# A change to a kernel

A Trainium2 kernel in raw Bass. Each change is traced through the code before it is run; then its result is given, and at the end why.

## The inputs

From the reference program:

~~~python
kernel_name = 'mk_adj_resnorm_d1_adj_r2_788ee5'
_drawn_inputs = setup_inputs
def setup_inputs(seed: int=0):
    np.random.seed(seed)
    _w = jnp.asarray
    def _rec_inputs():
        import jax
        import jax.numpy as jnp
        _gk = jax.random.key(seed)
        x = -0.0002422 + 1 * jax.random.normal(jax.random.fold_in(_gk, 1), (32, 256, 512), jnp.float32)
        _a = jax.random.bernoulli(jax.random.fold_in(_gk, 2), 0.0625, (32, 256, 256))
        adj = _a.astype(jnp.int32)
        return (x, adj)
    x, adj = _rec_inputs()
    def _L0_gnn_setup():
        import jax, jax.numpy as jnp
        import numpy as np
        IN_DIM = 512
        OUT_DIM = 512
        BATCH = 128
        NUM_OBJS = 100
        key = jax.random.key(seed)
        k1, k2, k3, k4, k5 = jax.random.split(key, 5)
        stdv = 1.0 / np.sqrt(OUT_DIM)
        feature = jax.random.normal(k1, (BATCH, NUM_OBJS, IN_DIM), dtype=jnp.float32)
        graph = jax.random.randint(k2, (BATCH, NUM_OBJS, NUM_OBJS), 0, 2, dtype=jnp.int32)
        weight = jax.random.uniform(k3, (IN_DIM, OUT_DIM), dtype=jnp.float32, minval=-stdv, maxval=stdv)
        wq = jax.random.uniform(k4, (IN_DIM, OUT_DIM), dtype=jnp.float32, minval=-stdv, maxval=stdv)
        wk = jax.random.uniform(k5, (IN_DIM, OUT_DIM), dtype=jnp.float32, minval=-stdv, maxval=stdv)
        return {'feature': feature, 'graph': graph, 'weight': weight, 'wq': wq, 'wk': wk}
    _L0_gnn_all = _L0_gnn_setup()
    _L0_gnn_in = {k: v for k, v in _L0_gnn_all.items() if k in ('weight', 'wq', 'wk')}
    del _L0_gnn_all
    return {'x': x, 'adj': adj, 'L0_gnn_weight': _L0_gnn_in['weight'], 'L0_gnn_wq': _L0_gnn_in['wq'], 'L0_gnn_wk': _L0_gnn_in['wk']}
def setup_inputs(seed=0):
    import zlib
    import numpy as np
    out = dict(_drawn_inputs(seed))
    spreads = {}
    factors = {}
    for name, (base, spread) in spreads.items():
        noise = np.random.default_rng([zlib.crc32(name.encode()), seed]).standard_normal(out[name].shape)
        drawn = base * np.exp(spread * noise) if base else spread * noise
        out[name] = jnp.asarray(drawn.astype(out[name].dtype))
    for name, factor in factors.items():
        out[name] = (out[name] * factor).astype(out[name].dtype)
    return out
~~~

## The kernel

This version passes the check below. Parts that the changes do not touch are left out, as marked.

~~~python
from contextlib import ExitStack
import concourse.bass as bass
from concourse import mybir
ALU = mybir.AluOpType
ACT = mybir.ActivationFunctionType
F32 = mybir.dt.float32
F32R = mybir.dt.float32r
I32 = mybir.dt.int32
P = 128
EPS = 1e-5
P1, P7, P6, P5, P2, P3, P4 = range(7)
HALVES = 14
DONE = {(P2, 0): 1, (P1, 0): 2, (P1, 1): 3, (P7, 0): 4, (P6, 0): 5, (P6, 1): 6, (P7, 1): 7, (P5, 0): 8,
        (P5, 1): 9, (P2, 1): 10, (P3, 0): 11, (P3, 1): 12, (P4, 0): 13, (P4, 1): 14}
COPIES = 6
SUMS = 3
A11, A12, A21, A22 = range(4)
A_ORDER = (A11, A21, A12, A22)
S1, S2, S3, S4 = range(4)
S_ORDER = (S3, S2, S1, S4)
B11, B12, B21, B22, T1, T2, T3, D4 = range(8)
W_ORDER = (T1, T3, T2, D4)
G_PLACE = {B11: 0, B21: 1, B22: 2, T1: 3, T2: 4, T3: 5, D4: 6}
def gnn_resnorm(nc: bass.Bass, x, x_t, adj_t, w, wq_t, wk_t, out):
    B, N, D = x.shape
    PAIRS = B // 2
    K = D // P
    M = N // P
    R = 2 * M
# ... lines 30 to 35 left out
    with ExitStack() as ctx:
        def sb(name, shape, dt=F32):
            return ctx.enter_context(nc.sbuf_tensor(name, shape, dt))
        def bank(name):
            return ctx.enter_context(nc.psum_tensor(name, [P, 2, N], F32))
        def sem(name):
            return ctx.enter_context(nc.semaphore(name))
# ... lines 43 to 46 left out
        xt = sb("xt", [P, 4, 2, N])
        xs = sb("xs", [P, 4, 2, N])
        a_hi = sb("a_hi", [P, 2, 4, 2, N], F32R)
        a_lo = sb("a_lo", [P, 2, 4, 2, N], F32R)
# ... lines 51 to 54 left out
        parts = sb("parts", [P, 6, 2, N])
# ... lines 56 to 60 left out
        p_hi = sb("p_hi", [P, R, N], F32R)
        p_lo = sb("p_lo", [P, R, N], F32R)
        squares = sb("squares", [P, D])
        g_hi = sb("g_hi", [P, 7, 2, N], F32R)
        g_lo = sb("g_lo", [P, 7, 2, N], F32R)
# ... lines 66 to 69 left out
        var_eps = sb("var_eps", [P, R])
        rstd = sb("rstd", [P, R])
        minus_half = sb("minus_half", [P, R])
        c1, c2, c3, c22, c11, c21 = (parts[:, i] for i in range(6))
        w_raw, wq_raw = xn[:, 1], xn[:, 0]
        wk_raw = parts[:, 0:4].rearrange("q k j n -> q k (j n)")
        g_raw = wk_raw
        wq_hi, wq_lo = t_hi, t_lo
        wk_hi, wk_lo = a_hi[:, 1], a_lo[:, 1]
        def raw_block(raw, b):
            h, j = b // 2, b % 2
            return raw[:, 2 * h:2 * h + 2, j * N:(j + 1) * N]
        def g_sum(b):
            return xn[:, 0, b - T1].rearrange("q (j n) -> q j n", j=2)
        def w_sum(b):
            return raw_block(w_raw, {T1: B11, T2: B22, T3: B12, D4: B21}[b])
        chain = ctx.enter_context(nc.psum_tensor("chain", [P, 2, 2, N], F32))
        bank_y, bank_z = bank("bank_y"), bank("bank_z")
        chain_t, chain_v = chain[:, :, 0], chain[:, :, 1]
# ... lines 89 to 91 left out
        g_bank = s_bank + o_bank
        x0_loaded = [sem(f"x0_loaded{k}") for k in range(4)]
        w_loaded = [sem(f"w_loaded{k}") for k in range(K)]
        wq_loaded, wk_loaded, xt_loaded = sem("wq_loaded"), sem("wk_loaded"), sem("xt_loaded")
        xn_loaded = [sem(f"xn_loaded{s}") for s in range(2)]
        adj_loaded = [sem(f"adj_loaded{s}") for s in range(2)]
        y_stored = [sem(f"y_stored{s}") for s in range(2)]
        w_hi_ready, w_lo_ready = sem("w_hi_ready"), sem("w_lo_ready")
        wt_summed, wt_hi_ready, wt_lo_ready = sem("wt_summed"), sem("wt_hi_ready"), sem("wt_lo_ready")
        qk_hi_ready, qk_lo_ready = sem("qk_hi_ready"), sem("qk_lo_ready")
        g_filled, g_copied, g_hi_ready, g_lo_ready = (
            sem("g_filled"), sem("g_copied"), sem("g_hi_ready"), sem("g_lo_ready"))
        gt_summed, gt_hi_ready, gt_lo_ready = sem("gt_summed"), sem("gt_hi_ready"), sem("gt_lo_ready")
        a_hi_ready, a_lo_ready = sem("a_hi_ready"), sem("a_lo_ready")
        x_summed, s_hi_ready, s_lo_ready = sem("x_summed"), sem("s_hi_ready"), sem("s_lo_ready")
        filled, copied, summed = sem("filled"), sem("copied"), sem("summed")
        t0_filled, t_hi_ready, t_lo_ready = sem("t0_filled"), sem("t_hi_ready"), sem("t_lo_ready")
        v0_filled, v_hi_ready, v_lo_ready = sem("v0_filled"), sem("v_hi_ready"), sem("v_lo_ready")
# ... lines 110 to 115 left out
        def t_matrix(p):
            return 2 * p - 2
        def v_matrix(p):
            return 2 * p - 1
        block = ctx.enter_context(nc.Block())
        @block.sync
        def _(sp):
            def load_xt(p, second=False):
                if not second:
                    sp.wait_ge(x_summed, 4 * p - 4)
                sp.wait_ge(a_lo_ready, 4 * p)
                sp.dma_start(xt[:], x_t[p].rearrange("q (u k n) -> q u k n", u=4, k=2)).then_inc(xt_loaded, 16)
            def load_adj(p, slot):
                sp.dma_start(adj[:, slot], adj_t[p].rearrange("q (r n) -> q r n", r=R)).then_inc(adj_loaded[slot], 16)
            def load_xn(p, slot):
                sp.dma_start(xn[:, slot], x_rows[p]).then_inc(xn_loaded[slot], 16)
            def step(p, slot, stored, more=2):
                if more >= 2:
                    load_xt(p + 2)
                    sp.wait_ge(masked, 2 * p + 2)
                    load_adj(p + 2, slot)
                sp.wait_ge(normed, R * p)
                sp.dma_start(out_rows[p - 1], xn[:, 1 - slot]).then_inc(y_stored[1 - slot], 16)
                if more >= 1:
                    sp.wait_ge(y_stored[1 - slot], 16 * stored)
                    load_xn(p + 1, 1 - slot)
            x0 = x_t[0].rearrange("q (u k n) -> q u k n", u=4, k=2)
            for k, u in enumerate(A_ORDER):
                sp.dma_start(xt[:, u], x0[:, u]).then_inc(x0_loaded[k], 16)
                sp.dma_start(w_raw[:, k], w_rows[:, k]).then_inc(w_loaded[k], 16)
            sp.dma_start(wq_raw, wq_rows).then_inc(wq_loaded, 16)
            sp.dma_start(wk_raw, wk_rows).then_inc(wk_loaded, 16)
            load_xt(1, second=True)
            load_adj(0, 0)
            load_adj(1, 1)
            sp.wait_ge(gt_lo_ready, 4)
            load_xn(0, 0)
            load_xt(2)
            sp.wait_ge(wt_lo_ready, 4)
            load_xn(1, 1)
            sp.wait_ge(masked, 2)
            load_adj(2, 0)
            step(1, 1, 1)
# ... lines 159 to 165 left out
            for r in range(R):
                sp.wait_ge(normed, R * (PAIRS - 1) + r + 1)
                sp.dma_start(out_rows[PAIRS - 1][:, r], xn[:, 1, r]).then_inc(y_stored[1], 16)
            sp.wait_ge(y_stored[0], 16 * (PAIRS // 2))
            sp.wait_ge(y_stored[1], 16 * (PAIRS // 2 - 1 + R))
        @block.tensor
        def _(pe):
            def add_chunk(dst, a, b, first, last, shared=False):
                nc.tensor.matmul(dst, a[0], b[0], start=first, stop=False, skip_group_check=shared)
                nc.tensor.matmul(dst, a[0], b[1], start=False, stop=False, skip_group_check=shared)
                return nc.tensor.matmul(dst, a[1], b[0], start=False, stop=last, skip_group_check=shared)
            LEFT = {P1: A11, P2: A12, P4: A22, P6: S2, P5: S1, P7: S3, P3: S4}
            RIGHT = {P1: B11, P2: B21, P4: D4, P6: T2, P5: T1, P7: T3, P3: B22}
            def opens(i, c):
                return i in (P1, P2) or (i, c) == (P7, 0)
            def closes(i):
                return i in (P2, P3, P4)
            def left_parts(i, slot):
                u = LEFT[i]
                if i in (P1, P2, P4):
                    return a_hi[:, slot, u], a_lo[:, slot, u]
                return s_hi[:, u], s_lo[:, u]
            def t_half(i, c, slot, to):
                xh, xl = left_parts(i, slot)
                b, cols = G_PLACE[RIGHT[i]], slice(c * P, (c + 1) * P)
                for k in range(2):
                    last = add_chunk(to[:, c], (g_hi[:, b, k, cols], g_lo[:, b, k, cols]),
                                     (xh[:, k], xl[:, k]), k == 0 and opens(i, c), k == 1 and closes(i), i != P2)
                last.then_inc(filled, 1)
            def v_half(i, c, slot, to):
                xh, xl = left_parts(i, slot)
                b, rows = RIGHT[i], slice(c * P, (c + 1) * P)
                for k in range(2):
                    last = add_chunk(to[:, c], (xh[:, k, rows], xl[:, k, rows]),
                                     (w_hi[:, b, k], w_lo[:, b, k]), k == 0 and opens(i, c), k == 1 and closes(i), i != P2)
                last.then_inc(filled, 1)
            def copy_taken(m, n):
                pe.wait_ge(copied, COPIES * m + n)
            def sum_taken(m, n):
                pe.wait_ge(summed, SUMS * m + n)
            def x_split(p, n):
                pe.wait_ge(a_lo_ready, 4 * p + n)
            def xs_split(p, n):
                pe.wait_ge(s_lo_ready, 4 * p - 4 + n)
            def fill_t(p, slot, first=False):
                m = t_matrix(p)
                if first:
                    pe.wait_ge(gt_lo_ready, 4)
                else:
                    sum_taken(m - 1, 2)
                x_split(p, 3)
                t_half(P2, 0, slot, bank_z)
                if not first:
                    pe.wait_ge(v_lo_ready, 4 * p - 1)
                t_half(P1, 0, slot, chain_t)
                t_half(P1, 1, slot, chain_t)
                if not first:
                    sum_taken(m - 1, 3)
                xs_split(p, 1)
                t_half(P7, 0, slot, bank_y)
# ... lines 226 to 245 left out
                t_half(P4, 1, slot, bank_y)
            def fill_v(p, slot, first=False):
                m = v_matrix(p)
                if first:
                    pe.wait_ge(wt_lo_ready, 4)
                v_half(P2, 0, slot, bank_z)
                v_half(P1, 0, slot, chain_v)
# ... lines 253 to 271 left out
            def v0_parts(r, k):
                a, rows = (r // M) * 2 + k // 2, slice(r % M * P, (r % M + 1) * P)
                b, kk = k // 2 * 2, k % 2
                return ((a_hi[:, 0, a, kk, rows], a_lo[:, 0, a, kk, rows]),
                        (w_hi[:, b:b + 2, kk], w_lo[:, b:b + 2, kk]))
            def fill_first_v():
                for k in range(K):
                    pe.wait_ge(w_hi_ready, k + 1)
                    for r in range(R - 1):
                        pe.wait_ge(a_hi_ready, 2 * (k // 2) + r // M + 1)
                        left, right = v0_parts(r, k)
                        nc.tensor.matmul(ring[r], left[0], right[0], start=(k == 0), stop=False)
                    pe.wait_ge(w_lo_ready, k + 1)
                    for r in range(R - 1):
                        pe.wait_ge(a_lo_ready, 2 * (k // 2) + r // M + 1)
                        left, right = v0_parts(r, k)
                        nc.tensor.matmul(ring[r], left[0], right[1], start=False, stop=False)
                        last = nc.tensor.matmul(ring[r], left[1], right[0], start=False, stop=(k == K - 1))
                        if k == K - 1:
                            last.then_inc(v0_filled, 1)
            def fill_last_of_first_v():
                for k in range(K):
                    left, right = v0_parts(R - 1, k)
                    last = add_chunk(o_bank[0][:], left, right, k == 0, k == K - 1)
                last.then_inc(v0_filled, 1)
            def g_chunk(j, k):
                half, cols = j // 2, slice(j % 2 * P, (j % 2 + 1) * P)
                return add_chunk(g_bank[j][:], (wq_hi[:, k, half, cols], wq_lo[:, k, half, cols]),
                                 (wk_hi[:, k], wk_lo[:, k]), k == 0, k == K - 1)
            def fill_g():
                for k in range(K):
                    pe.wait_ge(qk_lo_ready, 2 * k + 2)
                    for j in range(2):
                        last = g_chunk(j, k)
                        if k == K - 1:
                            last.then_inc(g_filled, 1)
                for j in range(2, K):
                    for k in range(K):
                        last = g_chunk(j, k)
                    last.then_inc(g_filled, 1)
            def g_parts(k, j):
                kk, cols = k % 2, slice(j % 2 * P, (j % 2 + 1) * P)
                if k < 2 and j >= 2:
                    return p_hi[:, kk, cols], p_lo[:, kk, cols]
                b = G_PLACE[k // 2 * 2 + j // 2]
                return g_hi[:, b, kk, cols], g_lo[:, b, kk, cols]
            def fill_first_t():
                for k in range(K):
                    pe.wait_ge(g_lo_ready, (2, 4, 5, 6)[k])
                    h, kk = k // 2, k % 2
                    for j in range(K):
                        if k == 0 and j < R - 1:
                            pe.wait_ge(v_lo_ready, j + 1)
                        last = add_chunk(ring[j], g_parts(k, j), (a_hi[:, 0, h::2, kk], a_lo[:, 0, h::2, kk]),
                                         k == 0, k == K - 1)
                        if k == K - 1:
                            last.then_inc(t0_filled, 1)
# ... lines 329 to 354 left out
            def step(p, slot, first=False):
                fill_t(p, slot, first)
                fill_o(p - 1, first)
                fill_s(p, slot)
                fill_v(p, slot, first)
# ... lines 360 to 372 left out
        def _(act):
            def split_a(p, slot, k):
                if k == 0:
                    act.wait_ge(xt_loaded, 16 * p)
                a = A_ORDER[k]
                nc.scalar.copy(a_hi[:, slot, a], xt[:, a]).then_inc(a_hi_ready, 1)
            def split_s(p, s, first=False):
                act.wait_ge(x_summed, 4 * p - 4 + s + 1)
                if not first:
                    used_by = {S3: P7, S2: P6, S1: P5, S4: P3}[s]
                    act.wait_ge(filled, HALVES * v_matrix(p - 1) + DONE[used_by, 1])
                nc.scalar.copy(s_hi[:, s], xs[:, s]).then_inc(s_hi_ready, 1)
            def copy_part(m, i, c, src, dst, reader, first=False):
                if not first:
                    act.wait_ge(summed, SUMS * (m - 1) + reader)
                act.wait_ge(filled, HALVES * m + DONE[i, c])
                nc.scalar.copy(dst[:, c], src[:, c]).then_inc(copied, 1)
            def copy_p1(m, src, first=False):
                copy_part(m, P1, 0, src, c1, 2, first)
                copy_part(m, P1, 1, src, c1, 2, first)
            def copy_p6(m, src, first=False):
                copy_part(m, P6, 0, src, c2, 3, first)
                copy_part(m, P6, 1, src, c2, 3, first)
            def copy_p5(m, src, first=False):
                copy_part(m, P5, 0, src, c3, 1, first)
                copy_part(m, P5, 1, src, c3, 1, first)
            def split_t(p, u):
                m = t_matrix(p)
                if u == A12:
                    act.wait_ge(filled, HALVES * m + DONE[P3, 1])
                    whole = chain_t
                else:
                    act.wait_ge(summed, SUMS * m + {A22: 1, A11: 2, A21: 3}[u])
                    whole = {A22: c22, A11: c11, A21: c21}[u]
                nc.scalar.copy(t_hi[:, u], whole).then_inc(t_hi_ready, 1)
            def split_v(p, u):
                m = v_matrix(p)
                if u == A12:
                    act.wait_ge(filled, HALVES * m + DONE[P3, 1])
                    whole = chain_v
                else:
                    act.wait_ge(summed, SUMS * m + {A22: 1, A11: 2, A21: 3}[u])
                    whole = {A22: c22, A11: c11, A21: c21}[u]
                g, j = u // 2, u % 2
                nc.scalar.copy(v_hi[:, M * g:M * g + M, j], whole).then_inc(v_hi_ready, 1)
            def exponent(p, r):
                act.wait_ge(max_ready, R * p + r + 1)
                nc.scalar.activation(soft[:, r], soft[:, r], ACT.Exp, bias=neg_max[:, r:r + 1],
                                     scale=-1.0, accum_out=exp_sum[:, r:r + 1]).then_inc(exp_ready, 1)
            def split_p(p, r):
                if r == 0:
                    act.wait_ge(inv_ready, p + 1)
                nc.scalar.activation(p_hi[:, r], soft[:, r], ACT.Copy,
                                     scale=inv_sum[:, r:r + 1]).then_inc(p_hi_ready, 1)
            def centred_squares(p, slot, r, by_tile=False):
                if by_tile:
                    act.wait_ge(mean_ready, p + 1 + r)
                elif r == 0:
                    act.wait_ge(mean_ready, p + 1)
                if by_tile or r > 0:
                    act.wait_ge(squared, R * p + r)
                nc.scalar.activation(squares[:], xn[:, slot, r], ACT.Square, bias=neg_mean[:, r:r + 1],
                                     accum_out=square_sum[:, r:r + 1]).then_inc(squared, 1)
            def step(p, slot, more=True, first=False):
                m = t_matrix(p)
                copy_p1(m, chain_t, first)
                split_p(p - 1, 0)
                copy_p6(m, chain_t, first)
                split_p(p - 1, 1)
                copy_p5(m, chain_t, first)
                split_p(p - 1, 2)
                act.wait_ge(s_filled, 2 * p)
                split_t(p, A22)
                split_p(p - 1, 3)
                split_t(p, A11)
                split_t(p, A12)
                if more:
                    split_a(p + 1, 1 - slot, 0)
                split_t(p, A21)
                if more:
                    for k in range(1, 4):
                        split_a(p + 1, 1 - slot, k)
                for r in range(R):
                    centred_squares(p - 1, 1 - slot, r)
                exponent(p, 0)
                exponent(p, 1)
                m = v_matrix(p)
                copy_p1(m, chain_v)
                exponent(p, 2)
                copy_p6(m, chain_v)
                exponent(p, 3)
                copy_p5(m, chain_v)
                if more:
                    split_s(p + 1, S3)
                    split_s(p + 1, S2)
                act.wait_ge(o_filled, R * p)
                split_v(p, A22)
                if more:
                    split_s(p + 1, S1)
                split_v(p, A11)
                split_v(p, A12)
                if more:
                    split_s(p + 1, S4)
                split_v(p, A21)
            def split_first_v(r):
                act.wait_ge(v0_filled, r + 1)
                nc.scalar.copy(v_hi[:, r], ring[r] if r < R - 1 else o_bank[0][:]).then_inc(v_hi_ready, 1)
            def split_g(j):
                act.wait_ge(g_filled, j + 1)
                if j < 2:
                    nc.scalar.mul(g_hi[:, G_PLACE[B11], j], g_bank[j][:, 0], -1.0).then_inc(g_hi_ready, 1)
                    nc.scalar.mul(p_hi[:, j], g_bank[j][:, 1], -1.0).then_inc(g_hi_ready, 1)
                else:
                    b = G_PLACE[B21]
                    nc.scalar.mul(g_hi[:, b:b + 2, j - 2], g_bank[j][:], -1.0).then_inc(g_hi_ready, 1)
                if j == 0:
                    act.wait_ge(qk_lo_ready, 2 * K)
                nc.scalar.mul(g_raw[:, j], g_bank[j][:].rearrange("q j n -> q (j n)"), -1.0).then_inc(g_copied, 1)
            def split_gt(b):
                act.wait_ge(gt_summed, b - T1 + 1)
                nc.scalar.copy(g_hi[:, G_PLACE[b]], g_sum(b)).then_inc(gt_hi_ready, 1)
            def split_wt(b):
                act.wait_ge(wt_summed, W_ORDER.index(b) + 1)
                nc.scalar.copy(w_hi[:, b], w_sum(b)).then_inc(wt_hi_ready, 1)
            def split_first_t(j):
                act.wait_ge(t0_filled, j + 1)
                nc.scalar.copy(t_hi[:, j // 2::2, j % 2], ring[j]).then_inc(t_hi_ready, 1)
            for k, u in enumerate(A_ORDER):
                act.wait_ge(x0_loaded[k], 16)
                nc.scalar.copy(a_hi[:, 0, u], xt[:, u]).then_inc(a_hi_ready, 1)
                act.wait_ge(w_loaded[k], 16)
                b = k // 2 * 2
                nc.scalar.copy(w_hi[:, b:b + 2, k % 2],
                               w_raw[:, k].rearrange("q (j n) -> q j n", j=2)).then_inc(w_hi_ready, 1)
            act.wait_ge(wq_loaded, 16)
            act.wait_ge(wk_loaded, 16)
            for k in range(K):
                nc.scalar.copy(wq_hi[:, k], wq_raw[:, k].rearrange("q (j n) -> q j n", j=2)).then_inc(qk_hi_ready, 1)
                nc.scalar.copy(wk_hi[:, k], wk_raw[:, k].rearrange("q (j n) -> q j n", j=2)).then_inc(qk_hi_ready, 1)
            for r in range(R - 1):
                split_first_v(r)
# ... lines 514 to 519 left out
            split_gt(T1)
            split_gt(T2)
            split_gt(T3)
            split_gt(D4)
            for j in range(K):
                split_first_t(j)
            for b in W_ORDER:
                split_wt(b)
            split_first_v(R - 1)
            for r in range(R):
                exponent(0, r)
            act.wait_ge(gt_summed, 4)
            act.wait_ge(g_lo_ready, 6)
            step(1, 1, first=True)
            step(2, 0)
            with act.Fori(1, PAIRS // 2 - 1) as i:
                step(2 * i + 1, 1)
                step(2 * i + 2, 0)
            step(PAIRS - 1, 1, more=False)
            for r in range(R):
                split_p(PAIRS - 1, r)
            for r in range(R):
                centred_squares(PAIRS - 1, 1, r, by_tile=True)
        @block.vector
        def _(dve):
            def rest(dst, whole, hi):
                return nc.vector.tensor_tensor(dst, whole, hi.bitcast(F32), ALU.subtract)
            def sum_c22(m):
                dve.wait_ge(copied, COPIES * m + 6)
                dve.wait_ge(filled, HALVES * m + DONE[P7, 1])
                nc.vector.tensor_tensor(c22, c3, bank_y[:], ALU.add).then_inc(summed, 1)
            def sum_c11(m):
                dve.wait_ge(copied, COPIES * m + 2)
                dve.wait_ge(filled, HALVES * m + DONE[P2, 1])
                nc.vector.tensor_tensor(c11, c1, bank_z[:], ALU.add).then_inc(summed, 1)
            def sum_c21(m):
                dve.wait_ge(copied, COPIES * m + 4)
                dve.wait_ge(filled, HALVES * m + DONE[P4, 1])
                nc.vector.tensor_tensor(c21, c2, bank_y[:], ALU.add).then_inc(summed, 1)
            AT = {A22: 1, A11: 2, A12: 3, A21: 4}
            def split_t(p, u):
                dve.wait_ge(t_hi_ready, 4 * p + AT[u])
                whole = {A22: c22, A11: c11, A12: chain_t, A21: c21}[u]
                rest(t_lo[:, u], whole, t_hi[:, u]).then_inc(t_lo_ready, 1)
            def split_v(p, u):
                dve.wait_ge(v_hi_ready, 4 * p + AT[u])
                whole = {A22: c22, A11: c11, A12: chain_v, A21: c21}[u]
                rows, j = slice(u // 2 * M, u // 2 * M + M), u % 2
                rest(v_lo[:, rows, j], whole, v_hi[:, rows, j]).then_inc(v_lo_ready, 1)
            def mask(p, slot, turn, g):
                if g == 0:
                    dve.wait_ge(adj_loaded[slot], 16 * turn + 16)
                dve.wait_ge(s_filled, 2 * p + g + 1)
                nc.vector.scalar_tensor_tensor(
                    out=soft[:, g * M:(g + 1) * M], in0=adj[:, slot, g * M:(g + 1) * M], scalar=0.0,
                    in1=s_bank[g][:], op0=ALU.not_equal, op1=ALU.mult).then_inc(masked, 1)
            def relu_max(p, r):
                dve.wait_ge(masked, 2 * p + r // M + 1)
                nc.vector.tensor_scalar(soft[:, r], soft[:, r], 0.0, None, ALU.min, ALU.min,
                                        accum_out=neg_max[:, r:r + 1]).then_inc(max_ready, 1)
            def invert(p):
                dve.wait_ge(exp_ready, R * p + R)
                nc.vector.reciprocal(inv_sum[:], exp_sum[:]).then_inc(inv_ready, 1)
            def split_p(p, r):
                if r == 0:
                    dve.wait_ge(inv_ready, p + 1)
                dve.wait_ge(p_hi_ready, R * p + r + 1)
                nc.vector.scalar_tensor_tensor(
                    out=p_lo[:, r], in0=soft[:, r], scalar=inv_sum[:, r:r + 1],
                    in1=p_hi[:, r].bitcast(F32), op0=ALU.mult, op1=ALU.subtract).then_inc(p_lo_ready, 1)
            def residual(p, slot, turn, r):
                if r == 0:
                    dve.wait_ge(xn_loaded[slot], 16 * turn + 16)
                dve.wait_ge(o_filled, R * p + r + 1)
                nc.vector.scalar_tensor_tensor(
                    out=xn[:, slot, r], in0=o_bank[r % 2][:].rearrange("q j n -> q (j n)"), scalar=1.0,
                    in1=xn[:, slot, r], op0=ALU.mult, op1=ALU.add,
                    accum_out=y_sum[:, r:r + 1]).then_inc(added, 1)
            def means(p):
                dve.wait_ge(added, R * p + R)
                nc.vector.tensor_scalar_mul(neg_mean[:], y_sum[:], -1.0 / D).then_inc(mean_ready, 1)
            def variances(p):
                dve.wait_ge(squared, R * p + R)
                nc.vector.tensor_scalar(var_eps[:], square_sum[:], 1.0 / D, EPS, ALU.mult,
                                        ALU.add).then_inc(var_ready, 1)
            def normalise(p, slot, r):
                if r == 0:
                    dve.wait_ge(rstd_ready, p + 1)
                nc.vector.tensor_scalar(xn[:, slot, r], xn[:, slot, r], neg_mean[:, r:r + 1], rstd[:, r:r + 1],
                                        ALU.add, ALU.mult).then_inc(normed, 1)
            def step(p, slot, turn):
                before = turn if slot == 1 else turn - 1
                m = t_matrix(p)
                split_p(p - 1, 0)
                split_p(p - 1, 1)
                sum_c22(m)
                split_p(p - 1, 2)
                sum_c11(m)
                split_t(p, A22)
                split_p(p - 1, 3)
                split_t(p, A11)
                split_t(p, A12)
                sum_c21(m)
                residual(p - 1, 1 - slot, before, 0)
                split_t(p, A21)
                for r in range(1, R):
                    residual(p - 1, 1 - slot, before, r)
                means(p - 1)
                mask(p, slot, turn, 0)
                relu_max(p, 0)
                relu_max(p, 1)
                variances(p - 1)
                mask(p, slot, turn, 1)
                relu_max(p, 2)
                relu_max(p, 3)
                for r in range(R):
                    normalise(p - 1, 1 - slot, r)
                m = v_matrix(p)
                invert(p)
                sum_c22(m)
                sum_c11(m)
                split_v(p, A22)
                split_v(p, A11)
                split_v(p, A12)
                sum_c21(m)
                split_v(p, A21)
            def split_first_v(r):
                dve.wait_ge(v_hi_ready, r + 1)
                rest(v_lo[:, r], ring[r] if r < R - 1 else o_bank[0][:], v_hi[:, r]).then_inc(v_lo_ready, 1)
            def split_g(j):
                dve.wait_ge(g_hi_ready, (2, 4, 5, 6)[j])
                dve.wait_ge(g_copied, j + 1)
                rows = g_raw[:, j].rearrange("q (j n) -> q j n", j=2)
                if j < 2:
                    b = G_PLACE[B11]
                    rest(g_lo[:, b, j], rows[:, 0], g_hi[:, b, j]).then_inc(g_lo_ready, 1)
                    rest(p_lo[:, j], rows[:, 1], p_hi[:, j]).then_inc(g_lo_ready, 1)
                else:
                    b = G_PLACE[B21]
                    rest(g_lo[:, b:b + 2, j - 2], rows, g_hi[:, b:b + 2, j - 2]).then_inc(g_lo_ready, 1)
            def sum_gt(b, left, right):
                nc.vector.tensor_tensor(g_sum(b), left, right, ALU.subtract).then_inc(gt_summed, 1)
            def split_gt(b):
                dve.wait_ge(gt_hi_ready, b - T1 + 1)
                rest(g_lo[:, G_PLACE[b]], g_sum(b), g_hi[:, G_PLACE[b]]).then_inc(gt_lo_ready, 1)
            def split_first_t(j):
                dve.wait_ge(t_hi_ready, j + 1)
                rest(t_lo[:, j // 2::2, j % 2], ring[j], t_hi[:, j // 2::2, j % 2]).then_inc(t_lo_ready, 1)
            for k, u in enumerate(A_ORDER):
                dve.wait_ge(a_hi_ready, k + 1)
                rest(a_lo[:, 0, u], xt[:, u], a_hi[:, 0, u]).then_inc(a_lo_ready, 1)
                dve.wait_ge(w_hi_ready, k + 1)
                b = k // 2 * 2
                rest(w_lo[:, b:b + 2, k % 2], w_raw[:, k].rearrange("q (j n) -> q j n", j=2),
                     w_hi[:, b:b + 2, k % 2]).then_inc(w_lo_ready, 1)
            for k in range(K):
                dve.wait_ge(qk_hi_ready, 2 * k + 2)
                rest(wq_lo[:, k], wq_raw[:, k].rearrange("q (j n) -> q j n", j=2),
                     wq_hi[:, k]).then_inc(qk_lo_ready, 1)
                rest(wk_lo[:, k], wk_raw[:, k].rearrange("q (j n) -> q j n", j=2), wk_hi[:, k]).then_inc(qk_lo_ready, 1)
            for r in range(R - 1):
                split_first_v(r)
            for j in range(K):
                split_g(j)
            dve.wait_ge(qk_lo_ready, 2 * K)
            sum_gt(T1, raw_block(g_raw, B12), raw_block(g_raw, B11))
            dve.wait_ge(gt_summed, 1)
            sum_gt(T2, raw_block(g_raw, B22), g_sum(T1))
            sum_gt(T3, raw_block(g_raw, B22), raw_block(g_raw, B12))
            dve.wait_ge(gt_summed, 2)
            sum_gt(D4, raw_block(g_raw, B21), g_sum(T2))
            for b in (T1, T2, T3, D4):
                split_gt(b)
            for j in range(K):
                split_first_t(j)
            split_first_v(R - 1)
            for g in range(2):
# ... lines 697 to 699 left out
            invert(0)
            step(1, 1, 0)
            step(2, 0, 1)
            with dve.Fori(1, PAIRS // 2 - 1) as i:
                step(2 * i + 1, 1, i)
                step(2 * i + 2, 0, i + 1)
            step(PAIRS - 1, 1, PAIRS // 2 - 1)
            for r in range(R):
                split_p(PAIRS - 1, r)
            def mean_of(r):
                dve.wait_ge(added, R * (PAIRS - 1) + r + 1)
                nc.vector.tensor_scalar_mul(neg_mean[:, r:r + 1], y_sum[:, r:r + 1],
                                            -1.0 / D).then_inc(mean_ready, 1)
            def variance_of(r):
                dve.wait_ge(squared, R * (PAIRS - 1) + r + 1)
                nc.vector.tensor_scalar(var_eps[:, r:r + 1], square_sum[:, r:r + 1], 1.0 / D, EPS, ALU.mult,
                                        ALU.add).then_inc(var_ready, 1)
            def normalise_last(r):
                dve.wait_ge(rstd_ready, PAIRS + r)
                nc.vector.tensor_scalar(xn[:, 1, r], xn[:, 1, r], neg_mean[:, r:r + 1], rstd[:, r:r + 1],
                                        ALU.add, ALU.mult).then_inc(normed, 1)
            for r in range(R):
                residual(PAIRS - 1, 1, PAIRS // 2 - 1, r)
# ... lines 723 to 731 left out
        def _(pool):
            def sum_x(p, first=False):
                pool.wait_ge(xt_loaded, 16 * p)
                if not first:
                    pool.wait_ge(s_lo_ready, 4 * p - 4)
                nc.gpsimd.tensor_tensor(xs[:, S1], xt[:, A21], xt[:, A22], ALU.add).then_inc(x_summed, 1)
                pool.wait_ge(x_summed, 4 * p - 3)
                nc.gpsimd.tensor_tensor(xs[:, S2], xs[:, S1], xt[:, A11], ALU.subtract).then_inc(x_summed, 1)
                nc.gpsimd.tensor_tensor(xs[:, S3], xt[:, A11], xt[:, A21], ALU.subtract).then_inc(x_summed, 1)
                pool.wait_ge(x_summed, 4 * p - 2)
                nc.gpsimd.tensor_tensor(xs[:, S4], xt[:, A12], xs[:, S2], ALU.subtract).then_inc(x_summed, 1)
            def split_a(p, slot):
                for k, a in enumerate(A_ORDER):
                    pool.wait_ge(a_hi_ready, 4 * p + k + 1)
                    nc.gpsimd.tensor_tensor(a_lo[:, slot, a], xt[:, a], a_hi[:, slot, a].bitcast(F32),
                                            ALU.subtract).then_inc(a_lo_ready, 1)
            def split_s(p):
                for k, s in enumerate(S_ORDER):
                    pool.wait_ge(s_hi_ready, 4 * p - 4 + k + 1)
                    nc.gpsimd.tensor_tensor(s_lo[:, s], xs[:, s], s_hi[:, s].bitcast(F32),
                                            ALU.subtract).then_inc(s_lo_ready, 1)
            def reciprocal_root(p):
                pool.wait_ge(var_ready, p + 1)
                nc.gpsimd.tensor_tensor(rstd[:], var_eps[:], minus_half[:], ALU.pow).then_inc(rstd_ready, 1)
            def step(p, slot):
                sum_x(p + 1)
                split_a(p + 1, 1 - slot)
                reciprocal_root(p - 1)
                split_s(p + 1)
            nc.gpsimd.memset(minus_half[:], -0.5).then_inc(half_ready, 1)
            pool.wait_ge(half_ready, 1)
            pool.wait_ge(qk_lo_ready, 2 * K)
            sum_x(1, first=True)
            nc.gpsimd.tensor_tensor(w_sum(T1), raw_block(w_raw, B12), raw_block(w_raw, B11),
                                    ALU.subtract).then_inc(wt_summed, 1)
            pool.wait_ge(wt_summed, 1)
            nc.gpsimd.tensor_tensor(w_sum(T3), raw_block(w_raw, B22), raw_block(w_raw, B12),
                                    ALU.subtract).then_inc(wt_summed, 1)
            nc.gpsimd.tensor_tensor(w_sum(T2), raw_block(w_raw, B22), w_sum(T1), ALU.subtract).then_inc(wt_summed, 1)
            pool.wait_ge(wt_summed, 3)
            nc.gpsimd.tensor_tensor(w_sum(D4), raw_block(w_raw, B21), w_sum(T2), ALU.subtract).then_inc(wt_summed, 1)
            split_a(1, 1)
            split_s(1)
            for k, b in enumerate(W_ORDER):
                pool.wait_ge(wt_hi_ready, k + 1)
                nc.gpsimd.tensor_tensor(w_lo[:, b], w_sum(b), w_hi[:, b].bitcast(F32),
                                        ALU.subtract).then_inc(wt_lo_ready, 1)
            step(1, 1)
            step(2, 0)
# ... lines 781 to 784 left out
            for r in range(R):
                pool.wait_ge(var_ready, PAIRS + r)
                nc.gpsimd.tensor_tensor(rstd[:, r:r + 1], var_eps[:, r:r + 1], minus_half[:, r:r + 1],
                                        ALU.pow).then_inc(rstd_ready, 1)
def kernel(x, adj, L0_gnn_weight, L0_gnn_wq, L0_gnn_wk):
# ... lines 790 to 793 left out
    B, N, D = x.shape
# ... lines 795 to 805 left out
    args = [nc.dram_tensor(f"in_{name}", a.shape, mybir.dt.from_np(a.dtype), kind="ExternalInput").ap()
            for name, a in arrays.items()]
    out = nc.dram_tensor("out", x.shape, F32, kind="ExternalOutput").ap()
# ... lines 809 to 812 left out
~~~

## The check

Each version is built for the chip and then run in the instruction-level simulator with its race detector on. The run must end, and the outputs must be finite and agree with the reference within bounds. A version can fail by a data race, a semaphore race, a deadlock, NaN or inf, wrong values, a read of memory that it has not written, or a refusal by the build. The simulator fills memory that was never written with NaN and refuses most reads of bytes that still belong to an earlier tile. The race detector takes semaphore waits and drains, with what follows from them, as order. Queue order serves between TensorE's matmuls and transposes, except in the row-tile case below; on another engine it does not order a compute instruction's write after an earlier compute instruction's read, whatever the distance. It also counts as data races, when nothing orders them, two engines on one PSUM bank and 32-partition quadrant, reads included; two matmuls from different row tiles of one tiling mode into one bank and quadrant; and two Pool instructions in which different Q7 cores both read or both write the same 16 partitions, the cores being counted from each operand's start partition. A wait on an engine's compute instruction covers its earlier compute instructions. Most reads of SBUF or PSUM bytes last written under another tensor's name are refused, padding included.

## Change 1, to the kernel above

~~~diff
--- before.py
+++ after.py
@@ -73,12 +73,14 @@
         c1, c2, c3, c22, c11, c21 = (parts[:, i] for i in range(6))
         w_raw, wq_raw = xn[:, 1], xn[:, 0]
         wk_raw = parts[:, 0:4].rearrange("q k j n -> q k (j n)")
-        g_raw = wk_raw
         wq_hi, wq_lo = t_hi, t_lo
         wk_hi, wk_lo = a_hi[:, 1], a_lo[:, 1]
         def raw_block(raw, b):
             h, j = b // 2, b % 2
             return raw[:, 2 * h:2 * h + 2, j * N:(j + 1) * N]
+        b12 = parts[:, 0]
+        def quarter(x, k):
+            return x[:, k // 2::2, k % 2]
         def g_sum(b):
             return xn[:, 0, b - T1].rearrange("q (j n) -> q j n", j=2)
         def w_sum(b):
@@ -99,8 +101,8 @@
         w_hi_ready, w_lo_ready = sem("w_hi_ready"), sem("w_lo_ready")
         wt_summed, wt_hi_ready, wt_lo_ready = sem("wt_summed"), sem("wt_hi_ready"), sem("wt_lo_ready")
         qk_hi_ready, qk_lo_ready = sem("qk_hi_ready"), sem("qk_lo_ready")
-        g_filled, g_copied, g_hi_ready, g_lo_ready = (
-            sem("g_filled"), sem("g_copied"), sem("g_hi_ready"), sem("g_lo_ready"))
+        g_filled, g_hi_ready, g_lo_ready = sem("g_filled"), sem("g_hi_ready"), sem("g_lo_ready")
+        b12_copied = sem("b12_copied")
         gt_summed, gt_hi_ready, gt_lo_ready = sem("gt_summed"), sem("gt_hi_ready"), sem("gt_lo_ready")
         a_hi_ready, a_lo_ready = sem("a_hi_ready"), sem("a_lo_ready")
         x_summed, s_hi_ready, s_lo_ready = sem("x_summed"), sem("s_hi_ready"), sem("s_lo_ready")
@@ -140,8 +142,8 @@
                     sp.wait_ge(y_stored[1 - slot], 16 * stored)
                     load_xn(p + 1, 1 - slot)
             x0 = x_t[0].rearrange("q (u k n) -> q u k n", u=4, k=2)
-            for k, u in enumerate(A_ORDER):
-                sp.dma_start(xt[:, u], x0[:, u]).then_inc(x0_loaded[k], 16)
+            for k in range(K):
+                sp.dma_start(quarter(xt, k), quarter(x0, k)).then_inc(x0_loaded[k], 16)
                 sp.dma_start(w_raw[:, k], w_rows[:, k]).then_inc(w_loaded[k], 16)
             sp.dma_start(wq_raw, wq_rows).then_inc(wq_loaded, 16)
             sp.dma_start(wk_raw, wk_rows).then_inc(wk_loaded, 16)
@@ -216,7 +218,7 @@
                 x_split(p, 3)
                 t_half(P2, 0, slot, bank_z)
                 if not first:
-                    pe.wait_ge(v_lo_ready, 4 * p - 1)
+                    pe.wait_ge(v_lo_ready, 4 * p - 2)
                 t_half(P1, 0, slot, chain_t)
                 t_half(P1, 1, slot, chain_t)
                 if not first:
@@ -276,20 +278,21 @@
                         (w_hi[:, b:b + 2, kk], w_lo[:, b:b + 2, kk]))
             def fill_first_v():
                 for k in range(K):
+                    pe.wait_ge(a_hi_ready, k + 1)
                     pe.wait_ge(w_hi_ready, k + 1)
                     for r in range(R - 1):
-                        pe.wait_ge(a_hi_ready, 2 * (k // 2) + r // M + 1)
                         left, right = v0_parts(r, k)
                         nc.tensor.matmul(ring[r], left[0], right[0], start=(k == 0), stop=False)
+                    pe.wait_ge(a_lo_ready, k + 1)
                     pe.wait_ge(w_lo_ready, k + 1)
                     for r in range(R - 1):
-                        pe.wait_ge(a_lo_ready, 2 * (k // 2) + r // M + 1)
                         left, right = v0_parts(r, k)
                         nc.tensor.matmul(ring[r], left[0], right[1], start=False, stop=False)
                         last = nc.tensor.matmul(ring[r], left[1], right[0], start=False, stop=(k == K - 1))
                         if k == K - 1:
                             last.then_inc(v0_filled, 1)
             def fill_last_of_first_v():
+                pe.wait_ge(gt_summed, 8)
                 for k in range(K):
                     left, right = v0_parts(R - 1, k)
                     last = add_chunk(o_bank[0][:], left, right, k == 0, k == K - 1)
@@ -465,12 +468,18 @@
                 if more:
                     split_s(p + 1, S3)
                     split_s(p + 1, S2)
+                else:
+                    split_p(p, 0)
+                    split_p(p, 1)
                 act.wait_ge(o_filled, R * p)
                 split_v(p, A22)
                 if more:
                     split_s(p + 1, S1)
+                else:
+                    split_p(p, 2)
+                    split_p(p, 3)
+                split_v(p, A12)
                 split_v(p, A11)
-                split_v(p, A12)
                 if more:
                     split_s(p + 1, S4)
                 split_v(p, A21)
@@ -482,14 +491,14 @@
                 if j < 2:
                     nc.scalar.mul(g_hi[:, G_PLACE[B11], j], g_bank[j][:, 0], -1.0).then_inc(g_hi_ready, 1)
                     nc.scalar.mul(p_hi[:, j], g_bank[j][:, 1], -1.0).then_inc(g_hi_ready, 1)
+                    if j == 0:
+                        act.wait_ge(qk_lo_ready, 2 * K)
+                    nc.scalar.mul(b12[:, j], g_bank[j][:, 1], -1.0).then_inc(b12_copied, 1)
                 else:
                     b = G_PLACE[B21]
                     nc.scalar.mul(g_hi[:, b:b + 2, j - 2], g_bank[j][:], -1.0).then_inc(g_hi_ready, 1)
-                if j == 0:
-                    act.wait_ge(qk_lo_ready, 2 * K)
-                nc.scalar.mul(g_raw[:, j], g_bank[j][:].rearrange("q j n -> q (j n)"), -1.0).then_inc(g_copied, 1)
             def split_gt(b):
-                act.wait_ge(gt_summed, b - T1 + 1)
+                act.wait_ge(gt_summed, 2 * (b - T1) + 2)
                 nc.scalar.copy(g_hi[:, G_PLACE[b]], g_sum(b)).then_inc(gt_hi_ready, 1)
             def split_wt(b):
                 act.wait_ge(wt_summed, W_ORDER.index(b) + 1)
@@ -497,9 +506,9 @@
             def split_first_t(j):
                 act.wait_ge(t0_filled, j + 1)
                 nc.scalar.copy(t_hi[:, j // 2::2, j % 2], ring[j]).then_inc(t_hi_ready, 1)
-            for k, u in enumerate(A_ORDER):
+            for k in range(K):
                 act.wait_ge(x0_loaded[k], 16)
-                nc.scalar.copy(a_hi[:, 0, u], xt[:, u]).then_inc(a_hi_ready, 1)
+                nc.scalar.copy(quarter(a_hi[:, 0], k), quarter(xt, k)).then_inc(a_hi_ready, 1)
                 act.wait_ge(w_loaded[k], 16)
                 b = k // 2 * 2
                 nc.scalar.copy(w_hi[:, b:b + 2, k % 2],
@@ -523,21 +532,18 @@
             split_gt(D4)
             for j in range(K):
                 split_first_t(j)
+            split_first_v(R - 1)
             for b in W_ORDER:
                 split_wt(b)
-            split_first_v(R - 1)
             for r in range(R):
                 exponent(0, r)
-            act.wait_ge(gt_summed, 4)
-            act.wait_ge(g_lo_ready, 6)
+            act.wait_ge(gt_summed, 8)
             step(1, 1, first=True)
             step(2, 0)
             with act.Fori(1, PAIRS // 2 - 1) as i:
                 step(2 * i + 1, 1)
                 step(2 * i + 2, 0)
             step(PAIRS - 1, 1, more=False)
-            for r in range(R):
-                split_p(PAIRS - 1, r)
             for r in range(R):
                 centred_squares(PAIRS - 1, 1, r, by_tile=True)
         @block.vector
@@ -556,13 +562,13 @@
                 dve.wait_ge(copied, COPIES * m + 4)
                 dve.wait_ge(filled, HALVES * m + DONE[P4, 1])
                 nc.vector.tensor_tensor(c21, c2, bank_y[:], ALU.add).then_inc(summed, 1)
-            AT = {A22: 1, A11: 2, A12: 3, A21: 4}
+            T_AT, V_AT = {A22: 1, A11: 2, A12: 3, A21: 4}, {A22: 1, A12: 2, A11: 3, A21: 4}
             def split_t(p, u):
-                dve.wait_ge(t_hi_ready, 4 * p + AT[u])
+                dve.wait_ge(t_hi_ready, 4 * p + T_AT[u])
                 whole = {A22: c22, A11: c11, A12: chain_t, A21: c21}[u]
                 rest(t_lo[:, u], whole, t_hi[:, u]).then_inc(t_lo_ready, 1)
             def split_v(p, u):
-                dve.wait_ge(v_hi_ready, 4 * p + AT[u])
+                dve.wait_ge(v_hi_ready, 4 * p + V_AT[u])
                 whole = {A22: c22, A11: c11, A12: chain_v, A21: c21}[u]
                 rows, j = slice(u // 2 * M, u // 2 * M + M), u % 2
                 rest(v_lo[:, rows, j], whole, v_hi[:, rows, j]).then_inc(v_lo_ready, 1)
@@ -607,7 +613,7 @@
                     dve.wait_ge(rstd_ready, p + 1)
                 nc.vector.tensor_scalar(xn[:, slot, r], xn[:, slot, r], neg_mean[:, r:r + 1], rstd[:, r:r + 1],
                                         ALU.add, ALU.mult).then_inc(normed, 1)
-            def step(p, slot, turn):
+            def step(p, slot, turn, more=True):
                 before = turn if slot == 1 else turn - 1
                 m = t_matrix(p)
                 split_p(p - 1, 0)
@@ -638,36 +644,52 @@
                 invert(p)
                 sum_c22(m)
                 sum_c11(m)
+                if not more:
+                    split_p(p, 0)
+                    split_p(p, 1)
                 split_v(p, A22)
-                split_v(p, A11)
                 split_v(p, A12)
                 sum_c21(m)
+                split_v(p, A11)
+                if not more:
+                    split_p(p, 2)
+                    split_p(p, 3)
                 split_v(p, A21)
             def split_first_v(r):
                 dve.wait_ge(v_hi_ready, r + 1)
                 rest(v_lo[:, r], ring[r] if r < R - 1 else o_bank[0][:], v_hi[:, r]).then_inc(v_lo_ready, 1)
             def split_g(j):
+                def rest_of(dst, rows, hi):
+                    nc.vector.scalar_tensor_tensor(out=dst, in0=rows, scalar=-1.0, in1=hi.bitcast(F32), op0=ALU.mult,
+                                                   op1=ALU.subtract).then_inc(g_lo_ready, 1)
                 dve.wait_ge(g_hi_ready, (2, 4, 5, 6)[j])
-                dve.wait_ge(g_copied, j + 1)
-                rows = g_raw[:, j].rearrange("q (j n) -> q j n", j=2)
                 if j < 2:
                     b = G_PLACE[B11]
-                    rest(g_lo[:, b, j], rows[:, 0], g_hi[:, b, j]).then_inc(g_lo_ready, 1)
-                    rest(p_lo[:, j], rows[:, 1], p_hi[:, j]).then_inc(g_lo_ready, 1)
+                    rest_of(g_lo[:, b, j], g_bank[j][:, 0], g_hi[:, b, j])
+                    rest_of(p_lo[:, j], g_bank[j][:, 1], p_hi[:, j])
                 else:
                     b = G_PLACE[B21]
-                    rest(g_lo[:, b:b + 2, j - 2], rows, g_hi[:, b:b + 2, j - 2]).then_inc(g_lo_ready, 1)
-            def sum_gt(b, left, right):
-                nc.vector.tensor_tensor(g_sum(b), left, right, ALU.subtract).then_inc(gt_summed, 1)
+                    rest_of(g_lo[:, b:b + 2, j - 2], g_bank[j][:], g_hi[:, b:b + 2, j - 2])
+            def sum_gt(b, k):
+                dst = g_sum(b)[:, k]
+                if b == T1:
+                    dve.wait_ge(b12_copied, k + 1)
+                    nc.vector.tensor_tensor(dst, g_bank[k][:, 0], b12[:, k], ALU.add).then_inc(gt_summed, 1)
+                else:
+                    if b != T3:
+                        dve.wait_ge(gt_summed, (1 if b == T2 else 3) + k)
+                    block, less = {T2: (1, g_sum(T1)), T3: (1, b12), D4: (0, g_sum(T2))}[b]
+                    nc.vector.scalar_tensor_tensor(out=dst, in0=g_bank[2 + k][:, block], scalar=-1.0, in1=less[:, k],
+                                                   op0=ALU.mult, op1=ALU.subtract).then_inc(gt_summed, 1)
             def split_gt(b):
                 dve.wait_ge(gt_hi_ready, b - T1 + 1)
                 rest(g_lo[:, G_PLACE[b]], g_sum(b), g_hi[:, G_PLACE[b]]).then_inc(gt_lo_ready, 1)
             def split_first_t(j):
                 dve.wait_ge(t_hi_ready, j + 1)
                 rest(t_lo[:, j // 2::2, j % 2], ring[j], t_hi[:, j // 2::2, j % 2]).then_inc(t_lo_ready, 1)
-            for k, u in enumerate(A_ORDER):
+            for k in range(K):
                 dve.wait_ge(a_hi_ready, k + 1)
-                rest(a_lo[:, 0, u], xt[:, u], a_hi[:, 0, u]).then_inc(a_lo_ready, 1)
+                rest(quarter(a_lo[:, 0], k), quarter(xt, k), quarter(a_hi[:, 0], k)).then_inc(a_lo_ready, 1)
                 dve.wait_ge(w_hi_ready, k + 1)
                 b = k // 2 * 2
                 rest(w_lo[:, b:b + 2, k % 2], w_raw[:, k].rearrange("q (j n) -> q j n", j=2),
@@ -679,15 +701,15 @@
                 rest(wk_lo[:, k], wk_raw[:, k].rearrange("q (j n) -> q j n", j=2), wk_hi[:, k]).then_inc(qk_lo_ready, 1)
             for r in range(R - 1):
                 split_first_v(r)
-            for j in range(K):
+            dve.wait_ge(qk_lo_ready, 2 * K)
+            for j in range(M):
                 split_g(j)
-            dve.wait_ge(qk_lo_ready, 2 * K)
-            sum_gt(T1, raw_block(g_raw, B12), raw_block(g_raw, B11))
-            dve.wait_ge(gt_summed, 1)
-            sum_gt(T2, raw_block(g_raw, B22), g_sum(T1))
-            sum_gt(T3, raw_block(g_raw, B22), raw_block(g_raw, B12))
-            dve.wait_ge(gt_summed, 2)
-            sum_gt(D4, raw_block(g_raw, B21), g_sum(T2))
+                sum_gt(T1, j)
+            for j in range(M, K):
+                split_g(j)
+            for b in (T2, T3, D4):
+                for k in range(M):
+                    sum_gt(b, k)
             for b in (T1, T2, T3, D4):
                 split_gt(b)
             for j in range(K):
@@ -703,9 +725,7 @@
             with dve.Fori(1, PAIRS // 2 - 1) as i:
                 step(2 * i + 1, 1, i)
                 step(2 * i + 2, 0, i + 1)
-            step(PAIRS - 1, 1, PAIRS // 2 - 1)
-            for r in range(R):
-                split_p(PAIRS - 1, r)
+            step(PAIRS - 1, 1, PAIRS // 2 - 1, more=False)
             def mean_of(r):
                 dve.wait_ge(added, R * (PAIRS - 1) + r + 1)
                 nc.vector.tensor_scalar_mul(neg_mean[:, r:r + 1], y_sum[:, r:r + 1],
@@ -762,6 +782,8 @@
             pool.wait_ge(half_ready, 1)
             pool.wait_ge(qk_lo_ready, 2 * K)
             sum_x(1, first=True)
+            split_a(1, 1)
+            split_s(1)
             nc.gpsimd.tensor_tensor(w_sum(T1), raw_block(w_raw, B12), raw_block(w_raw, B11),
                                     ALU.subtract).then_inc(wt_summed, 1)
             pool.wait_ge(wt_summed, 1)
@@ -770,8 +792,6 @@
             nc.gpsimd.tensor_tensor(w_sum(T2), raw_block(w_raw, B22), w_sum(T1), ALU.subtract).then_inc(wt_summed, 1)
             pool.wait_ge(wt_summed, 3)
             nc.gpsimd.tensor_tensor(w_sum(D4), raw_block(w_raw, B21), w_sum(T2), ALU.subtract).then_inc(wt_summed, 1)
-            split_a(1, 1)
-            split_s(1)
             for k, b in enumerate(W_ORDER):
                 pool.wait_ge(wt_hi_ready, k + 1)
                 nc.gpsimd.tensor_tensor(w_lo[:, b], w_sum(b), w_hi[:, b].bitcast(F32),
~~~

### Trace

1. Hunks in order.
 - `g_raw` goes; `b12 = parts[:, 0]` and `quarter` arrive.
 - Semaphore `g_copied` goes; `b12_copied` arrives.
 - SP loads `x0` by quarter.
 - The PE wait in `fill_t` on `v_lo_ready` drops from 4p-1 to 4p-2.
 - `fill_first_v` waits on k+1 for `a_hi_ready` and `a_lo_ready`; `fill_last_of_first_v` waits `gt_summed` 8.
 - ACT `step`: for `more=False` the last `split_p` calls move in; V order becomes A22, A12, A11, A21.
 - ACT `split_g` writes `b12` for j<2 only; `split_gt` waits 2(b-T1)+2; quarter copies; `split_first_v(R - 1)` goes before `split_wt`; the `g_lo_ready` 6 wait is removed.
 - DVE: `T_AT`/`V_AT`; V order A22, A12, `sum_c21`, A11, A21; `split_g` and `sum_gt` read `g_bank` directly; the last `split_p` calls move.
 - Pool: `split_a(1, 1)` and `split_s(1)` go before the `w_sum` work.

2. Quarters. `quarter(x, k)` is `x[:, k // 2::2, k % 2]`: k=0 gives u 0 and 2 with kk 0; k=1 the same u with kk 1; k=2 and k=3 give u 1 and 3. `v0_parts(r, k)` reads a = (r//M)*2 + k//2, kk = k%2. For k=0, r=0..2 that is a=0 or 2, kk=0, exactly quarter 0. For k=3, a=1 or 3, kk=1, quarter 3. `pe.wait_ge(a_hi_ready, k + 1)` closes it. The partitions stay on dim 0. Both engines copy the same quarter, and the totals stay at 4.

3. Counts of `gt_summed`. DVE issues T1 k=0,1 (1,2), T2 (3,4), T3 (5,6), D4 (7,8). T2 with k=0 waits 1 and k=1 waits 2, covering `g_sum(T1)[:, k]`. D4 waits 3+k, covering T2. T3 reads `b12`, already waited at `b12_copied` k+1. ACT's `split_gt` waits 2, 4, 6, 8. Signs: B12 is minus `g_bank[k][:, 1]`, B11 minus `g_bank[k][:, 0]`, so T1 = bank + b12 = B12 - B11. T2 is -bank[2+k][:,1] - T1 = B22 - T1. The values agree.

4. New PSUM reads by DVE. Each has one PSUM input, with `b12`, `g_sum` or a hi part in SBUF, so the operand form is legal. Does an order still separate ACT's and DVE's reads of one `g_bank`? ACT for j=0 runs:
 - `nc.scalar.mul(g_hi[:, G_PLACE[B11], j], g_bank[j][:, 0], -1.0).then_inc(g_hi_ready, 1)`, value 1;
 - the `p_hi` mul, value 2;
 - `act.wait_ge(qk_lo_ready, 2 * K)`;
 - `nc.scalar.mul(b12[:, j], g_bank[j][:, 1], -1.0).then_inc(b12_copied, 1)`.

 DVE runs `dve.wait_ge(qk_lo_ready, 2 * K)`, then in `split_g(0)` `dve.wait_ge(g_hi_ready, (2, 4, 5, 6)[j])`, thus 2, then `rest_of(g_lo[:, b, j], g_bank[j][:, 0], g_hi[:, b, j])`. The value 2 comes from the `p_hi` mul, one instruction before the `b12` mul. The removed line `dve.wait_ge(g_copied, j + 1)` used to cover ACT's last read of the bank. Its replacement, `dve.wait_ge(b12_copied, k + 1)`, stands in `sum_gt(T1, j)`, after both `rest_of` instructions.

5. Is it the same bank? A bank tensor is `[P, 2, N]` F32 with N=256: 2*256*4 = 2048 bytes, one whole bank. The declarations of `s_bank` and `o_bank` are left out, but `g_bank[j][:, 0]` and `[:, 1]` are the halves of one `[P, 2, N]` tensor filled by one matmul of 512 columns, and one matmul output fits one bank. ACT reads half 1 and DVE half 0 on all partitions. The Trainium skill's PSUM page says that two engines on one bank and quadrant collide even when both read and their columns are disjoint.

6. Does anything order the `b12` mul before `rest_of`, or after it? ACT waits only for `qk_lo_ready` 8, raised by DVE well before. For j=1, ACT's `b12[:, 1]` mul follows g_hi 4, and DVE waits 4, so the same pair occurs again. For j=0, g_hi 2 is the sole gate. Nothing orders the two reads. This holds at startup, before any loop.

7. For j=2 and 3, ACT's last read of the bank is the `g_hi` mul (5, 6), which DVE waits for. No overlap there.

8. V order. For pair p-1 the A12 lo part is count 4(p-1)+2 = 4p-2, so `pe.wait_ge(v_lo_ready, 4 * p - 2)` protects the `chain_v` banks, which `chain_t` shares. What else did 4p-1 cover? DVE's `split_v(p-1, A11)` reads `c11`; the next `sum_c11` on DVE writes it. Before, A11 was count 2 and the PE wait plus `filled` P2,1 ordered that write. Now A11 is count 3, uncovered by 4p-2, and `sum_c21` stands before it, so `sum_taken(m - 1, 3)` misses it too. For p=2 the write waits `copied` 6m+2 and `filled` +10. ACT's copies wait for summed values up to `sum_c21` only, and `p_hi_ready` comes from ACT instructions that wait on `inv_ready`. No printed wait returns from `split_v(1, A11)` before `sum_c11`. Lines 226 to 245 of `fill_t` are left out and might hold one, so this is a second, less certain race.

9. Other places. `fill_last_of_first_v` writes `o_bank[0]`, which is `g_bank[2]`, read by DVE up to D4; `gt_summed` 8 covers that. `split_first_v(R - 1)` before `split_wt` needs `v0_filled` R. Its PE issue place is left out, but DVE also reaches its own `split_first_v` without needing W. The Pool move needs `a_hi_ready` and `s_hi_ready` from ACT. Those ACT lines are partly left out (514 to 519); if they lie before `split_wt`, as the printed order suggests, no cycle forms. The `p` splits in the last step wait for `inv_ready`, raised by `invert(p)` before `sum_c22`, and ACT issues `split_p(p, 0)` ahead of A22. DVE waits `p_hi_ready` after `sum_c11`. No cycle appears.

10. Weighing. The values and counts hold up, and no deadlock shows. The pair ACT `b12` read and DVE `rest_of` read on `g_bank[0]` is unordered on every schedule and is met in the prologue. The `c11` write after read comes later, from pair 2. The race detector should report a PSUM bank conflict, a data race.

Verdict before the run: it fails with a data race (chance of passing: 5 in 100).

### Result

The version failed with a data race.

~~~text
PsumBankConflict: PSUM bank conflict (core 0): DVE READ(s_bank0) and the earlier Activation READ(s_bank0) both use PSUM bank 4, partitions 0-31, and nothing orders them: the earlier instruction is Activation instruction #22 and engine DVE is only synchronized with Activation instructions through #21.
Prior Instruction I-2014 : ACT Activation wait:S[qk_lo_ready]>=8 out=[dt.float32@parts_set:[[3072, 128], [1, 256]]] in=[dt.float32@s_bank0_set+256:[[512, 128], [1, 256]], 0, -1, 0] func=ActivationFunctionType.Identity  update:S[b12_copied]++1
Current Instruction I-2756 : DVE TensorScalarPtr wait:S[g_hi_ready]>=2 out=[dt.float32r@g_lo_set:[[3584, 128], [1, 256]]] in=[dt.float32@s_bank0_set:[[512, 128], [1, 256]], -1, dt.float32@g_hi_set:[[3584, 128], [1, 256]]] op0=AluOpType.mult reverse0=False op1=AluOpType.subtract reverse1=False apply_transpose=False is_tensor_scalar_addr=False is_scalar_tensor_tensor=True is_tensor_tensor_scan=False negate_second_output=False  update:S[g_lo_ready]++1
~~~

## Trying a fix

Steps 4 to 6 found it: Activation #22 is the `b12` mul on `s_bank0`, and DVE's `g_hi_ready` 2 reaches only #21. A repair can put `b12_copied` before `rest_of`. Step 8's `c11` hazard, likely open, needs a `v_lo_ready` wait.

~~~diff
--- before.py
+++ after.py
@@ -621,4 +621,5 @@
                 sum_c22(m)
                 split_p(p - 1, 2)
+                dve.wait_ge(v_lo_ready, 4 * p)
                 sum_c11(m)
                 split_t(p, A22)
@@ -666,4 +667,5 @@
                 if j < 2:
                     b = G_PLACE[B11]
+                    dve.wait_ge(b12_copied, j + 1)
                     rest_of(g_lo[:, b, j], g_bank[j][:, 0], g_hi[:, b, j])
                     rest_of(p_lo[:, j], g_bank[j][:, 1], p_hi[:, j])
@@ -674,5 +676,4 @@
                 dst = g_sum(b)[:, k]
                 if b == T1:
-                    dve.wait_ge(b12_copied, k + 1)
                     nc.vector.tensor_tensor(dst, g_bank[k][:, 0], b12[:, k], ALU.add).then_inc(gt_summed, 1)
                 else:
~~~

Moving the `b12_copied` wait ahead of both `rest_of` calls puts ACT's last read of each of the first two banks before DVE's first, and still covers `sum_gt(T1, j)`. ACT needs only `qk_lo_ready` 8 there, raised earlier by DVE, so no cycle forms. At step p, `v_lo_ready` reaches exactly 4p through DVE instructions already issued, so that wait cannot block. The remaining risk is a hidden fault around left-out prologue lines after the reordering. Chance of passing: 83 in 100.

The patched version passed the check.

The run confirms that the conflict is gone and no other fault shows; the patched version was not run on a chip. The patch cures the fault, giving up the overlap of ACT's `b12` mul with `rest_of`. The `v_lo_ready` wait rests on a guess at left-out lines, was not tested alone, and at 4p also covers A21, which `c11` does not need. "ACT needs only `qk_lo_ready` 8" is false: `act.wait_ge(g_filled, j + 1)` gates it too.

## Why change 1 failed

The rule comes from the check and the Trainium skill's PSUM page: two engines on one bank and 32-partition quadrant conflict when nothing orders them, even when both only read and their columns are disjoint. Before the change, DVE read the SBUF copy `g_raw` after `g_copied`, and not the bank at that point.

The skill page measures overlapping ScalarE and VectorE reads as raising `PSUM_COLLISION` and mostly returning wrong data. A run on a chip would meet this whenever the two reads overlap (none was made).

The trace in hindsight. The forecast was right. Steps 4, 5 and 6 decided it, and their conclusions hold. In step 5, "filled by one matmul of 512 columns" is wrong in number: twelve such matmuls, three for each of four `k`, accumulate into the bank. In step 6, "ACT waits only for `qk_lo_ready` 8" leaves out `act.wait_ge(g_filled, j + 1)`, which does not order the two reads either.

Step 8's second race on `c11` was not reported, since the run stopped in the prologue. With A11 at count 4p-1, the PE wait of 4p-2 does not cover it. The patched version closes it in any case: `dve.wait_ge(v_lo_ready, 4 * p)` before `sum_c11(m)` covers all four splits of the previous pair. No run shows whether the race would have stopped a version without that wait. Step 8 rested partly on the left-out part of `fill_t`, and step 9 on left-out Activation and PE lines; the passing run showed no deadlock there.

To carry over. When a change makes an engine read a PSUM bank directly instead of an SBUF copy, check that each access by another engine to the same bank and 32-partition quadrant, reads included, is ordered before or after it; a wait for the operands it needs may not do that. When splits are reordered, recount which one each threshold still covers.
